# A change to a kernel

A Trainium2 kernel in raw Bass for eight cores. Each change is traced through the code before it is run; then its result is given, and at the end why.

## The inputs

The reference program's inputs, by name, type and shape, before any split over the cores:

~~~text
L0_attn_hidden_states: float32 [4, 2048, 4096]
L0_attn_Wq: float32 [4096, 4096]
L0_attn_Wk: float32 [4096, 1024]
L0_attn_Wv: float32 [4096, 1024]
L0_attn_Wo: float32 [4096, 4096]
L0_ffn_gate_qweight: int32 [4096, 1376]
L0_ffn_gate_scales: float32 [32, 11008]
L0_ffn_gate_qzeros: int32 [32, 1376]
L0_ffn_up_qweight: int32 [4096, 1376]
L0_ffn_up_scales: float32 [32, 11008]
L0_ffn_up_qzeros: int32 [32, 1376]
L0_ffn_down_qweight: int32 [11008, 512]
L0_ffn_down_scales: float32 [86, 4096]
L0_ffn_down_qzeros: int32 [86, 512]
~~~

## The kernel

This version passes the check below. Parts that the changes do not touch are left out, as marked.

~~~python
import numpy as np
from contextlib import ExitStack
import concourse.bass as bass
import concourse.mybir as mybir
from concourse.bass_utils import run_bass_kernel_spmd
F32 = mybir.dt.float32
BF16 = mybir.dt.bfloat16
I32 = mybir.dt.int32
I16 = mybir.dt.int16
ALU = mybir.AluOpType
AF = mybir.ActivationFunctionType
AX = mybir.AxisListType
# ... lines 13 to 19 left out
EPS = 1e-5
NEG = -30000.0
SCALE = float(1.0 / np.sqrt(np.float64(D)))
GROUPS = ([("V", 0, False), ("K", 0, False), ("K", 1, False), ("V", 1, False),
# ... lines 24 to 26 left out
TILES = ([(g, t) for t0 in (0, 4) for g in (0, 1) for t in range(t0, t0 + 4)]
         + [(g, t) for g in range(2, len(GROUPS)) for t in range(8)])
NT = len(TILES)
RING = 13
TILES += [(g, t) for g in range(len(GROUPS), len(GROUPS) + 8) for t in range(8)]
K_LIST = [i for i in range(NT) if GROUPS[TILES[i][0]][0] == "K"]
V_LIST = [i for i in range(NT) if GROUPS[TILES[i][0]][0] == "V"]
Q_LIST = [i for i in range(NT) if GROUPS[TILES[i][0]][0] == "Q"]
E_LIST = [i for i in range(NT) if GROUPS[TILES[i][0]][0] != "V"]
KT_LIST = [i for i in K_LIST if GROUPS[TILES[i][0]][2] or TILES[i][1] == 7]
KN = {i: n for n, i in enumerate(K_LIST)}
VN = {i: n for n, i in enumerate(V_LIST)}
QN = {i: n for n, i in enumerate(Q_LIST)}
EN = {i: n for n, i in enumerate(E_LIST)}
KTN = {i: n for n, i in enumerate(KT_LIST)}
BN = {i: n + 1 for n, i in enumerate(i for i in range(NT) if i not in QN)}
NB = len(BN)
ST_SLOT = {i: 15 + n if n < 8 else i + 1 for n, i in enumerate(V_LIST[:16])}
NG = len(GROUPS) + 8
# ... lines 46 to 57 left out
        return (80 + w // 4) * 16 + (w % 4) * 4 + kt - 80
    return (84 + w // 8) * 16 + (w % 8) * 2 + kt - 84
def down_tile_at(f):
    k = -(-(f - 4) * 5 // 12)
    return k if 4 <= f and k < 32 and 4 + k * 12 // 5 == f else None
# ... lines 63 to 68 stand in the diff
    def __init__(self):
        self.n = 0
    def next(self):
        self.n += 1
        return self.n
def build_program():
# ... lines 75 to 78 left out
    def dint(name, shape, dty):
        return nc.dram_tensor(name, shape, dty, kind="Internal").ap()
# ... lines 81 to 90 left out
    c_U = din("c_U", [128, 128], F32)
    c_cmask = din("c_cmask", [128, 128], F32)
    c_maskN = din("c_maskN", [128, 384], F32)
    c_maskF = din("c_maskF", [128, 384], F32)
# ... lines 95 to 101 stand in the diff
    h_sp = dint("h_sp", [2, 128, NF, 512], BF16)
    BASE = 16512
    XT, RG, R2, WW = BASE, BASE + 65536, BASE + 118784, BASE + 184320
    def sb(name, shape, dty, off):
        return nc.alloc_sbuf_tensor_at(name, shape, dty, offset=off)
    xt = [sb("xt0", [128, 32, 512], BF16, XT), sb("xt1", [128, 32, 512], BF16, XT + 32768)]
    oT = [sb("oT0", [128, 8, 4, 512], BF16, XT), sb("oT1", [128, 8, 4, 512], BF16, XT + 32768)]
    x1T = [sb("x1T0", [128, 32, 512], BF16, XT), sb("x1T1", [128, 32, 512], BF16, XT + 32768)]
    hb = [sb("hb0", [128, 35, 512], BF16, RG + 17408), sb("hb1", [128, 16, 512], BF16, RG),
          sb("hb2", [128, 35, 512], BF16, R2)]
    yrow = [sb(f"yrow{i}", [128, 4096], F32, XT + 16384 * i) for i in range(4)]
    P0 = XT + 49152
# ... lines 114 to 120 stand in the diff
    ring = [sb(f"ring{i}", [128, 4, 512], BF16, RG + 4096 * i) for i in range(RING)]
    ly = ([sb(f"ly{i}", [128, 512], F32, R2 + 58368 + 2048 * i) for i in range(3)]
          + [sb(f"ly{i}", [128, 512], F32, WW + 23808 + 2048 * (i - 3)) for i in range(3, 5)]
          + [sb(f"ly{i}", [128, 512], F32, RG + 40960 + 2048 * (i - 5)) for i in range(5, NLY)])
# ... lines 125 to 139 left out
    el_m = sb("el_m", [128, 512], F32, R2 + 58880)
# ... lines 141 to 147 left out
    wd.append(sb("wd3", [128, 4, 8, 128], BF16, WW + 6912))
    wst = sb("wst", [128, 93, 128], BF16, RG + 17408)
    dpk = [sb("dpk0", [128, 93, 16], I32, R2 + 59136), sb("dpk1", [128, 93, 16], I32, RG + 41216)]
    ident = sb("ident", [128, 128], BF16, WW)
    Uc = sb("Uc", [128, 128], F32, WW + 256)
# ... lines 153 to 159 stand in the diff
    cos = sb("cos", [128, 9, 64], F32, WW + 6912)
    sin = sb("sin", [128, 9, 64], F32, WW + 9216)
    sqr = [sb(f"sqr{i}", [128, 512], BF16, WW + 11520 + 1024 * i) for i in range(2)]
    qtr = [sb(f"qtr{i}", [128, 512], BF16, WW + 13568 + 1024 * i) for i in range(2)]
    ek = [sb(f"ek{i}", [128, 512], F32, WW + 15616 + 2048 * i) for i in range(2)]
    ga = [sb(f"ga{i}", [128, 512], F32, WW + 19712 + 2048 * i) for i in range(2)]
    Ts = sb("Ts", [128, 8, 128], F32, WW + 23808)
    xr = [sb(f"xr{i}", [128, 512], F32, WW + 6912 + 2048 * i) for i in range(2)]
    junk = [sb(f"junk{i}", [128, 512], BF16, WW + 11520 + 1024 * i) for i in range(4)]
    junk2 = [sb(f"junk2{i}", [128, 512], BF16, WW + 19712 + 1024 * i) for i in range(4)]
    Y = [sb(f"Y{i}", [128, 512], F32, WW + 15616 + 2048 * i) for i in range(4)]
    ss = [sb(f"ss{i}", [128, 2, 128], F32, WW + 3840 + 1024 * i) for i in range(2)]
    hst = [sb(f"hst{i}", [128, 512], BF16, WW + 6912 + 1024 * i) for i in range(4)]
    SG = [sb(f"SG{i}", [128, 512], F32, WW + 11520 + 2048 * i) for i in range(2)]
    dss = [sb(f"dss{i}", [128, 7, 128], BF16, WW + 19712 + 1792 * i) for i in range(2)]
    X1 = ([sb(f"X1{i}", [128, 512], F32, WW + 15616 + 2048 * i) for i in range(2)]
          + [sb(f"X1{i}", [128, 512], F32, WW + 23808 + 2048 * (i - 2)) for i in range(2, 4)])
    st = sb("st", [128, 2, 8, 8], F32, WW + 27904)
    lnp = [sb(f"lnp{i}", [128, 8, 7], F32, WW + 3072 + 256 * i) for i in range(2)]
    ps = es.enter_context(nc.psum_tensor("ps", [128, 8, 512], F32))
    def bank(i):
        return ps[:, i, :]
# ... lines 182 to 189 stand in the diff
    pe_T, pe_S, pe_PB, pe_VB, pe_O = (sem(n) for n in ("pe_T", "pe_S", "pe_PB", "pe_VB", "pe_O"))
    pe_x1, pe_gu, pe_dn, pe_wd = (sem(n) for n in ("pe_x1", "pe_gu", "pe_dn", "pe_wd"))
    dv_step, dv_bank, dv_nm, dv_ko, dv_sk = (sem(n) for n in ("dv_step", "dv_bank", "dv_nm", "dv_ko", "dv_sk"))
    dv_skT, dv_halo, dv_Tp, dv_T, dv_snm = (sem(n) for n in ("dv_skT", "dv_halo", "dv_Tp", "dv_T", "dv_snm"))
    dv_sq, dv_q, dv_PT, dv_P = (sem(n) for n in ("dv_sq", "dv_q", "dv_PT", "dv_P"))
    dv_eps, dv_st, dv_row, dv_te = sem("dv_eps"), sem("dv_st"), sem("dv_row"), sem("dv_te")
    dv_pk, dv_ws, dv_h = (sem(n) for n in ("dv_pk", "dv_ws", "dv_h"))
    dv_dpk, dv_wd, dv_y2, dv_st2, dv_out = (sem(n) for n in ("dv_dpk", "dv_wd", "dv_y2", "dv_st2", "dv_out"))
    ac_step, ac_e, ac_l, ac_enG, ac_G = (sem(n) for n in ("ac_step", "ac_e", "ac_l", "ac_enG", "ac_G"))
    ac_se, ac_qT, ac_PTp, ac_Sb = (sem(n) for n in ("ac_se", "ac_qT", "ac_PTp", "ac_Sb"))
    ac_O, ac_sq, ac_row, ac_te, ac_sg, ac_x1, ac_sq2, ac_out = (
        sem(n) for n in ("ac_O", "ac_sq", "ac_row", "ac_te", "ac_sg", "ac_x1", "ac_sq2", "ac_out"))
    ac_st, ac_st2 = sem("ac_st"), sem("ac_st2")
    d_c, d_cb = sem("d_c"), sem("d_cb")
    d_xp = [sem(f"d_xp{i}") for i in range(8)]
# ... lines 205 to 211 stand in the diff
    d_yst = [sem(f"d_yst{i}") for i in range(4)]
    d_ly = [sem(f"d_ly{i}") for i in range(NLY)]
    d_pk, d_ss = [sem("d_pk0"), sem("d_pk1")], [sem("d_ss0"), sem("d_ss1")]
    d_hst = [sem(f"d_hst{i}") for i in range(4)]
    d_hb = [sem(f"d_hb{i}") for i in range(len(HP))]
    d_dpk, d_dss = [sem("d_dpk0"), sem("d_dpk1")], [sem("d_dss0"), sem("d_dss1")]
    d_x1 = [sem(f"d_x1{i}") for i in range(4)]
    d_wst, d_wd = sem("d_wst"), [sem(f"d_wd{i}") for i in range(4)]
    d_out0, d_out1 = sem("d_out0"), sem("d_out1")
# ... lines 221 to 223 left out
    def kind(i):
        return GROUPS[TILES[i][0]][0] if 0 <= i < NT else None
    def main(i):
        return GROUPS[TILES[i][0]][2]
    def col(i):
# ... lines 229 to 239 stand in the diff
            if i >= 8:
                t.wait_ge(ac_G, KN[i])
                nq = sum(1 for q in Q_LIST if q < i)
                if nq:
                    t.wait_ge(dv_snm, nq)
            t.matmul(bank(i if i < 8 else 3), Uc[:], ga[i % 2][:], start=True, stop=True).then_inc(pe_G, 1)
        def dense_mm(i, c, b):
            g, tt = TILES[i]
            w_ = ring[(8 * g + c) % RING] if g else first_w[c]
            for j in range(4 * c, 4 * c + 4):
                if i >= NT:
                    x = oT[tt // 4][:, c, tt % 4, (j % 4) * 128:(j % 4 + 1) * 128]
                else:
                    x = (xt if main(i) else xp)[tt // 4][:, j, (tt % 4) * 128:(tt % 4 + 1) * 128]
                mm = t.matmul(bank(b), x, w_[:, j % 4, :], start=(j == 0), stop=(j == 31))
            return mm
        def dense(i):
            g, tt = TILES[i]
# ... lines 258 to 264 stand in the diff
                t.wait_ge(dv_bank, BN[i - 2])
            for c in range(8):
                if tt == 0:
                    n = 8 * g + c
                    t.wait_ge(d_ring[n % RING], 16 * ring_use(n))
                if i == 32:
                    t.wait_ge(d_xp[c], 32)
                elif i == 36:
                    t.wait_ge(d_xm1[c], 32)
                if i in (NT, NT + 4) and c == 0:
                    t.wait_ge(d_oT[tt // 4], 112)
                if NT <= i < NT + 8 and c == 7:
                    t.wait_ge(ac_O, 57 + tt)
                mm = dense_mm(i, c, i % 2)
                if i >= 8 * NG - 4 and c % 2 == 0:
                    row_quarter(4 * (i - 8 * NG + 4) + c // 2)
                if c == 7:
                    mm.then_inc(pe_dense, 1)
                elif tt == 7:
                    mm.then_inc(pe_w, 1)
        def key_transposes(i):
            n = KTN[i]
            src = ko if main(i) else None
# ... lines 288 to 291 left out
            if main(i):
                t.wait_ge(dv_ko, KN[i] + 1)
# ... lines 294 to 296 left out
            for h in range(4):
                mm = t.transpose(TBb[:, 512 + h * 128:512 + (h + 1) * 128],
                                 sqr[i % 2][:, h * 128:(h + 1) * 128], ident[:])
                if src is not None:
                    mm = t.transpose(TBb[:, h * 128:(h + 1) * 128],
                                     src[:, tok(i), h * 128:(h + 1) * 128], ident[:])
            mm.then_inc(pe_KT, 1)
        def state_sum(i):
            n, tt = VN[i], tok(i)
            t.wait_ge(dv_ko, n + 1)
            t.wait_ge(ac_G, 4)
            t.wait_ge(dv_bank, BN[i])
# ... lines 309 to 311 left out
            for h in range(4):
                mm = t.matmul(ps[:, 6, h * 128:(h + 1) * 128], ko_p[:, tt, h * 128:(h + 1) * 128],
                              v_[:, h * 128:(h + 1) * 128], start=True, stop=True)
            mm.then_inc(pe_D, 1)
        def q_transposes(i):
# ... lines 317 to 322 left out
            for h in range(4):
                mm = t.transpose(TBb[:, 512 + h * 128:512 + (h + 1) * 128],
                                 sqr[i % 2][:, h * 128:(h + 1) * 128], ident[:])
            for h in range(4):
                mm = t.transpose(TBb[:, h * 128:(h + 1) * 128],
                                 qtr[i % 2][:, h * 128:(h + 1) * 128], ident[:])
            mm.then_inc(pe_T, 1)
        def scores(i):
            n, tt = QN[i], tok(i)
            if n % 32 == 0:
                t.wait_ge(dv_halo, col(i) // 4 + 1)
                t.wait_ge(ac_G, 16 + 8 * (col(i) // 4 + 1))
# ... lines 335 to 339 left out
            for h in range(4):
                mm = t.matmul(ps[:, 3 + h // 2, (h % 2) * 192:(h % 2 + 1) * 192],
                              sqT[n % 2][:, h * 128:(h + 1) * 128],
                              skT[:, col(i) % 4, tt * 128:tt * 128 + 192], start=True, stop=True)
            mm.then_inc(pe_S, 1)
        def weights_T(i):
            n, tt, kv = QN[i], tok(i), col(i) % 4
            t.matmul(bank(5), koT[:, kv, tt * 128:(tt + 1) * 128], qT[n % 3][:], start=True, stop=True)
            t.wait_ge(dv_P, n + 1)
            for h in range(4):
                mm = t.matmul(ps[:, 5, h * 128:(h + 1) * 128], Pm[n % 2][:, h, 128:256], ident[:],
                              start=False, stop=True, skip_group_check=True)
            mm.then_inc(pe_PB, 1)
            for h in range(4):
                mm = t.matmul(ps[:, 6, h * 64:(h + 1) * 64], Pm[n % 2][:, h, 0:128], ident[:, 0:64],
                              start=True, stop=True)
            if tt < 7:
                if n // 8 * 7 + tt:
                    t.wait_ge(dv_T, n // 8 * 7 + tt)
                mm = t.matmul(ps[:, 4, 384:512], ko[:, tt, kv * 128:(kv + 1) * 128],
                              vv[:, tt, kv * 128:(kv + 1) * 128], start=True, stop=True)
            mm.then_inc(pe_VB, 1)
        def outputs(i):
            n, tt, kv = QN[i], tok(i), col(i) % 4
            t.wait_ge(dv_PT, n + 1)
            t.wait_ge(ac_PTp, n + 1)
            t.matmul(bank(7), vv[:, tt, kv * 128:(kv + 1) * 128], PT[n % 2][:], start=True, stop=True)
            vp = vh[:, col(i) // 4, :] if tt == 0 else vv[:, tt - 1, :]
            t.matmul(bank(7).rearrange("p (h q) -> p h q", h=4)[:, :, 0:64],
                     vp[:, kv * 128:(kv + 1) * 128], PTp[n % 2][:],
                     start=False, stop=True, skip_group_check=True)
            t.matmul(bank(7), Sb[n % 2][:], qT[n % 3][:], start=False, stop=True,
                     skip_group_check=True).then_inc(pe_O, 1)
        def post(i):
# ... lines 374 to 385 left out
            if kind(i - 1) == "K" and i > 12:
                gsum(i - 1)
            if kind(i - 1) == "Q":
                q_transposes(i - 1)
        def row_quarter(n):
# ... lines 391 to 396 left out
            tb = ps[:, 4 + q, :].bitcast(BF16)
            for j in range(8):
                mm = t.transpose(tb[:, j * 128:(j + 1) * 128],
                                 xrow[r % 4][:].rearrange("t a b -> t (a b)")
                                 .rearrange("t (p j) -> t j p", j=32)[:, 8 * q + j, :], ident[:])
            mm.then_inc(pe_x1, 1)
        for c in range(8):
            t.wait_ge(d_xp[c], 16)
            t.wait_ge(d_xm1[c], 16)
            for i in range(8):
                if i == 4:
                    t.wait_ge(d_ring[(8 + c) % RING], 16)
                mm = dense_mm(i, c, i)
                if c == 7:
                    mm.then_inc(pe_dense, 1)
        for c in range(8):
            if c % 2 == 0:
                t.wait_ge(d_xq[c // 2], 16)
            for i in range(8, 12):
                if c == 0:
                    t.wait_ge(dv_bank, BN[i - 8])
# ... lines 418 to 431 stand in the diff
            b = 2 * ((u + 1) % 4)
            t.wait_ge(dv_ws, f + 1)
            if u < 3:
                t.wait_ge(dv_te, (8, 15, 16)[u])
                t.wait_ge(ac_te, (8, 15, 16)[u])
            elif u == 3:
                t.wait_ge(dv_bank, NB + 64)
            for mat in range(2):
# ... lines 440 to 444 left out
                for kt in range(32):
                    if u == 0 and kt % 4 == 2:
                        row_quarter(16 + 8 * mat + kt // 4)
                    mm = t.matmul(bank(b + mat), ws[f % 4][:, mat * 33 + kt, :], x1T[half][:, kt, :],
                                  start=(kt == 0), stop=(kt == 31))
                mm.then_inc(pe_gu, 1)
        def down_mm(G, tt, c, kt):
            return t.matmul(bank(down_bank(G, tt)), hb_at(kt, kt + 1)[:, 0, tt * 128:(tt + 1) * 128],
                            wd[(11 * G + c) % 4][:, :, kt - CH[c][0], :], start=(kt == 0), stop=(kt == NF - 1))
# ... lines 454 to 460 stand in the diff
                    if G % 8 == 0:
                        for n, piece in enumerate(HP):
                            if piece[0] == kt:
                                t.wait_ge(d_hb[n], 16 * (G // 8 + 1))
                    for tt in range(4):
                        if kt == 0 and G < 2:
                            t.wait_ge(dv_h, 169 + 2 * G + tt // 2)
                        elif kt == 0:
                            t.wait_ge(dv_y2, 4 * (G - 2) + tt + 1)
                        mm = down_mm(G, tt, c, kt)
                        if kt == NF - 1:
                            mm.then_inc(pe_dn, 1)
# ... lines 473 to 479 stand in the diff
                for kt in range(*CH[c]):
                    mm = down_mm(15, tt, c, kt)
            mm.then_inc(pe_dn, 1)
    def dve_program(v):
        step = Count()
        def heads(b):
            return bank(b).rearrange("p (h d) -> p h d", h=4)
        def stat_of(what, i):
# ... lines 488 to 493 stand in the diff
            tt = tok(i) if main(i) else 8
            src = heads(bank_of(i))
            cs = cos[:, tt, :].unsqueeze(1).broadcast_to([128, 8, 64])
            sn = sin[:, tt, :].unsqueeze(1).broadcast_to([128, 4, 64])
            dst = Bb[:].rearrange("p (h d) -> p h d", h=4)
            v.wait_ge(d_c, 48)
            v.tensor_tensor(out=Ab[:].rearrange("p (e d) -> p e d", e=8),
                            in0=bank(bank_of(i)).rearrange("p (e d) -> p e d", e=8), in1=cs, op=ALU.mult)
# ... lines 502 to 504 left out
        def rope_sum(i):
            Ab, Bb = (A_m, B_m) if main(i) else (A_p, B_p)
            return v.tensor_tensor(out=sqr[i % 2][:], in0=Ab[:], in1=Bb[:], op=ALU.add)
        def k_front(i):
            if i not in KTN:
                negmax(i).then_inc(dv_nm, 1)
                return
            negmax(i)
            if KTN[i]:
                v.wait_ge(dv_sk, KTN[i])
            rope_products(i).then_inc(dv_nm, 1)
        def k_gate(i):
            if i in KTN:
# ... lines 518 to 520 left out
                v.wait_ge(dv_nm, EN[i] + 1)
                rope_sum(i).then_inc(dv_sk, 1)
            v.wait_ge(ac_l, KN[i] + 1)
            v.scalar_tensor_tensor(out=ga[i % 2][:], in0=bank(bank_of(i)), scalar=0.0, in1=ga[i % 2][:],
                                   op0=ALU.min, op1=ALU.subtract).then_inc(dv_bank, 1)
        def k_norm(i):
            n = KN[i]
            v.wait_ge(ac_e, EN[i] + 1)
# ... lines 529 to 532 left out
            dst = ko if main(i) else ko_p
            if 8 <= n < 16:
                v.wait_ge(pe_D, n - 7)
            for h in range(4):
                s = slice(h * 128, (h + 1) * 128)
                ins = v.scalar_tensor_tensor(out=dst[:, tok(i), s], in0=ek[i % 2][:, s],
                                             scalar=stat[:, 2, i % 2, h:h + 1], in1=ga[i % 2][:, s],
                                             op0=ALU.mult, op1=ALU.mult)
            ins.then_inc(dv_ko, 1)
        def k_evac(i):
# ... lines 543 to 546 left out
            if main(i):
                v.tensor_copy(out=koT[:, :, tok(i) * 128:(tok(i) + 1) * 128], in_=dec)
                v.tensor_copy(out=skT[:, :, 64 + tok(i) * 128:64 + (tok(i) + 1) * 128],
                              in_=rot).then_inc(dv_skT, 1)
            else:
                kc = col(i)
                v.tensor_copy(out=skTh[:, kc * 4:kc * 4 + 4, :], in_=rot[:, :, 64:128]).then_inc(dv_skT, 1)
        def halo(kc):
            v.wait_ge(dv_skT, 2)
            if kc:
                v.wait_ge(pe_S, 32)
            v.tensor_copy(out=skT[:, :, 0:64], in_=skTh[:, kc * 4:kc * 4 + 4, :]).then_inc(dv_halo, 1)
        def v_evac(i):
            n, tt = VN[i], tok(i)
            v.wait_ge(pe_dense, i + 1)
            if main(i):
# ... lines 563 to 565 left out
            elif tt == 7:
# ... lines 567 to 571 left out
            v.tensor_scalar(out=dst, in0=bank(bank_of(i)), scalar1=0.5, scalar2=0.0,
                            op0=ALU.mult, op1=ALU.add).then_inc(dv_bank, 1)
        def pre_state(i):
            n, tt, kc = VN[i], tok(i), VN[i] // 8
            v.wait_ge(pe_D, n + 1)
            if tt == 0:
                v.tensor_copy(out=Ts[:, kc * 4:kc * 4 + 4, :], in_=heads(6)).then_inc(dv_Tp, 1)
                return
            v.wait_ge(d_el[kc], 16 * tt)
# ... lines 581 to 587 stand in the diff
        def s_mask(i):
            n = QN[i]
            mk = maskF if tok(i) == 0 else maskN
            v.wait_ge(pe_S, n + 1)
            if n:
                v.wait_ge(ac_se, n)
            for b in range(2):
                ins = v.scalar_tensor_tensor(
                    out=sws[:, 2 * b:2 * b + 2, :].rearrange("p h c -> p (h c)"),
                    in0=ps[:, 3 + b, 0:384], scalar=SCALE, in1=mk[:], op0=ALU.mult, op1=ALU.add)
            ins.then_inc(dv_step, 1)
# ... lines 599 to 603 left out
        def s_norm(i):
# ... lines 605 to 608 left out
            for h in range(4):
                ins = v.tensor_scalar(out=Pm[n % 2][:, h, 64:256], in0=Pm[n % 2][:, h, 64:256],
                                      scalar1=stat[:, 5, i % 2, h:h + 1], scalar2=0.0,
                                      op0=ALU.mult, op1=ALU.add)
            ins.then_inc(dv_P, 1)
# ... lines 614 to 621 left out
        def q_sum(i):
# ... lines 623 to 625 left out
            v.wait_ge(dv_nm, EN[i] + 1)
            rope_sum(i).then_inc(dv_sq, 1)
        def q_norm(i):
            n = QN[i]
            kv = col(i) % 4
            v.wait_ge(ac_e, EN[i] + 1)
            v.reciprocal(out=stat_of(2, i), in_=stat_of(1, i)).then_inc(dv_step, 1)
            v.wait_ge(dv_step, step.next())
            v.wait_ge(ac_G, 16 + 8 * (col(i) // 4 + 1))
            for h in range(4):
                s = slice(h * 128, (h + 1) * 128)
                ins = v.scalar_tensor_tensor(out=qtr[i % 2][:, s], in0=ek[i % 2][:, s],
                                             scalar=stat[:, 2, i % 2, h:h + 1],
                                             in1=eG[:, tok(i), kv * 128:(kv + 1) * 128],
                                             op0=ALU.mult, op1=ALU.mult)
            ins.then_inc(dv_q, 1)
        def state(i):
            n = QN[i]
            kv = col(i)
            v.wait_ge(pe_VB, n + 1)
            v.wait_ge(ac_Sb, n + 1)
            if tok(i):
                v.wait_ge(dv_T, n // 8 * 7 + tok(i))
            v.wait_ge(d_el[kv // 4], 128)
            v.wait_ge(d_el[2 + kv // 4], 128)
            v.scalar_tensor_tensor(out=Ts[:, kv, :], in0=Ts[:, kv, :], scalar=el_before(i),
                                   in1=ps[:, 4, 384:512], op0=ALU.mult, op1=ALU.add).then_inc(dv_T, 1)
        def q_slot(i):
# ... lines 654 to 671 left out
            if kind(i - 3) == "Q" and tok(i - 3) < 7:
                state(i - 3)
        v_evac(0)
        v_evac(1)
# ... lines 676 to 689 stand in the diff
            v_evac(i)
        k_norm(7)
        for i in range(12, NT):
            if kind(i) == "V":
                v_evac(i)
            if kind(i) == "K":
                k_front(i)
# ... lines 697 to 706 left out
            if i == 34:
                v.wait_ge(d_cb, 64)
                halo(0)
                for b in range(2):
                    ins = v.memset(Pm[b][:, :, 0:64], 0.0)
            if i == 84:
                halo(1)
        def dq(f, p):
            b, z = f % 4, f % 2
            w16 = ws[b][:].bitcast(I16)
            if p < 4:
# ... lines 718 to 725 left out
                ins = v.tensor_scalar(out=w16[:, :, p * 32:(p + 1) * 32],
# ... lines 727 to 729 left out
                if p == 3:
                    ins.then_inc(dv_pk, 1)
            elif p < 6:
# ... lines 733 to 738 left out
            else:
# ... lines 740 to 743 left out
                ins = v.tensor_tensor(out=ws[b][:, j0:j0 + 16, :], in0=w16[:, j0:j0 + 16, :],
                                      in1=ss[z][:, m, :].unsqueeze(1).broadcast_to([128, 16, 128]),
                                      op=ALU.mult)
                if p == 9:
                    ins.then_inc(dv_ws, 1)
        def row_var(p, r, done, sums):
            z = lnp[p]
# ... lines 751 to 758 left out
        def row_pieces(r):
# ... lines 760 to 762 left out
            for g in (0, 2, 4, 5, 6):
                n = 7 * r + g
                v.wait_ge(d_ly[n % NLY], 16 * (n // NLY + 1))
                ins = v.tensor_scalar(out=xrow[r % 4][:, 4 * g:4 * g + 4, :].rearrange("p a b -> p (a b)"),
                                      in0=ly[n % NLY][:], scalar1=lnp[0][:, r, 2:3],
                                      scalar2=lnp[0][:, r, 4:5], op0=ALU.add, op1=ALU.mult)
            ins.then_inc(dv_row, 1)
        def row_evac(r):
            for q in (0, 2):
                v.wait_ge(pe_x1, 4 * r + q + 1)
# ... lines 773 to 785 stand in the diff
                v.wait_ge(d_yst[w % 4], 16 * (w // 4))
# ... lines 787 to 804 stand in the diff
            row_evac(r)
        def h_mult(u):
            v.wait_ge(ac_sg, u + 1)
            v.wait_ge(pe_gu, 2 * u + 2)
            if u >= 4:
                v.wait_ge(d_hst[u % 4], 16 * (u // 4))
            v.tensor_tensor(out=hst[u % 4][:], in0=bank(2 * ((u + 1) % 4) + 1), in1=SG[u % 2][:],
                            op=ALU.mult).then_inc(dv_h, 1)
        def dq_down(k):
# ... lines 814 to 821 left out
            for p in range(4):
                ins = v.tensor_scalar(out=w16[:, :, p * 32:(p + 1) * 32], in0=dpk[b][:].bitcast(I16),
                                      scalar1=4 * p, scalar2=15,
                                      op0=ALU.logical_shift_right, op1=ALU.bitwise_and)
            ins.then_inc(dv_dpk, 1)
            v.wait_ge(dv_dpk, k + 1)
            for s, (k0, k1) in enumerate(SEG):
                ins = v.tensor_tensor(out=w16[:, k0:k1, :], in0=w16[:, k0:k1, :],
                                      in1=w16[:, 86 + s, :].unsqueeze(1).broadcast_to([128, k1 - k0, 128]),
                                      op=ALU.subtract)
            ins.then_inc(dv_step, 1)
            v.wait_ge(dv_step, step.next())
            v.wait_ge(d_dss[b], 16 * (k // 2 + 1))
            for s, (k0, k1) in enumerate(SEG):
                ins = v.tensor_tensor(out=wst[:, k0:k1, :], in0=w16[:, k0:k1, :],
                                      in1=dss[b][:, s, :].unsqueeze(1).broadcast_to([128, k1 - k0, 128]),
                                      op=ALU.mult)
            ins.then_inc(dv_wd, 1)
# ... lines 840 to 851 left out
                    dq(f + 2, p)
            if f >= 3 and f + 3 < NF:
                for p in range(10):
                    dq(f + 3, p)
# ... lines 856 to 862 stand in the diff
            G, tt = z // 4, z % 4
            if z == 32:
                v.wait_ge(d_out0, 16 * 16)
            v.wait_ge(ac_x1, z + 1)
            v.wait_ge(pe_dn, z + 1)
            v.tensor_tensor(out=yrow[tt][:, 512 * (G % 8):512 * (G % 8) + 512], in0=bank(down_bank(G, tt)),
                            in1=X1[tt][:], op=ALU.add).then_inc(dv_y2, 1)
            if G == 15:
                row_var(1, 4 + tt, dv_st2, ac_sq2)
                out_rows(4 + tt)
            elif z == 31:
# ... lines 874 to 876 left out
    def act_program(a):
        step = Count()
        def exps(i):
            a.wait_ge(dv_nm, EN[i] + 1)
            for h in range(4):
                s = slice(h * 128, (h + 1) * 128)
                ins = a.activation(out=ek[i % 2][:, s], in_=ps[:, bank_of(i), s], func=AF.Exp,
                                   bias=stat[:, 0, i % 2, h:h + 1], scale=1.0,
# ... lines 885 to 894 stand in the diff
            a.wait_ge(ac_step, step.next())
            a.activation(out=g[:], in_=g[:], func=AF.Ln, bias=1.0).then_inc(ac_l, 1)
        def k_decay(i):
            n = KN[i]
            G = bank(i if i < 8 else 3)
            a.wait_ge(pe_G, n + 1)
# ... lines 901 to 911 stand in the diff
            if n < 56:
                if n >= 2:
                    a.wait_ge(d_ost[n % 2], 16 * (n // 2))
                dst = ost[n % 2][:]
            else:
                if tt >= 4:
                    a.wait_ge(pe_dense, NT)
                dst = oT[tt // 4][:, 7, tt % 4, :]
            a.activation(out=dst, in_=bank(7), func=AF.Copy).then_inc(ac_O, 1)
# ... lines 921 to 929 left out
        def s_exps(i):
# ... lines 931 to 934 left out
            for h in range(4):
                ins = a.activation(out=Pm[n % 2][:, h, 64:256], in_=sws[:, h, :], func=AF.Exp,
                                   bias=stat[:, 3, i % 2, h:h + 1], scale=1.0,
                                   accum_out=stat[:, 4, i % 2, h:h + 1])
            ins.then_inc(ac_se, 1)
        def prev_evac(i):
# ... lines 941 to 944 left out
            a.activation(out=PTp[n % 2][:], in_=ps[:, 6, 0:256].rearrange("p (h q) -> p h q", h=4),
                         func=AF.Copy).then_inc(ac_PTp, 1)
        def state_bf(i):
            n, kv = QN[i], col(i)
            if n >= 2:
                a.wait_ge(pe_O, n - 1)
            a.wait_ge(d_el[kv // 4], 128)
            a.wait_ge(d_el[2 + kv // 4], 128)
            a.wait_ge(dv_Tp, 16)
            if tok(i):
                a.wait_ge(dv_T, n // 8 * 7 + tok(i))
            a.activation(out=Sb[n % 2][:], in_=Ts[:, kv, :], func=AF.Identity,
                         scale=el_before(i)).then_inc(ac_Sb, 1)
# ... lines 958 to 970 left out
        k_front(4)
        k_front(5)
        k_decay(4)
        k_front(6)
        k_decay(5)
        k_front(7)
        k_decay(6)
        k_decay(7)
        for i in range(12, NT):
            if kind(i - 1) == "K" and i > 12:
                k_decay(i - 1)
            if kind(i) == "K":
                k_front(i)
# ... lines 984 to 991 left out
        def row_std(p, r, var, done):
            z = lnp[p]
# ... lines 994 to 997 left out
            a.activation(out=z[:, r, 4:5], in_=z[:, r, 4:5], func=AF.Exp, scale=-0.5).then_inc(ac_step, 1)
# ... lines 999 to 1001 left out
        def row_pieces(r):
# ... lines 1003 to 1005 left out
            for g in (1, 3, 7):
# ... lines 1007 to 1009 left out
                ins = a.activation(out=xrow[r % 4][:, 4 * g:4 * g + 4, :].rearrange("p a b -> p (a b)"),
                                   in_=Y[r % 4][:] if g == 7 else ly[n % NLY][:], func=AF.Identity,
                                   scale=lnp[0][:, r, 4:5], bias=lnp[0][:, r, 5:6])
            ins.then_inc(ac_row, 1)
        def row_evac(r):
            for q in (1, 3):
                a.wait_ge(pe_x1, 4 * r + q + 1)
                a.activation(out=x1T[r // 4][:, 8 * q:8 * q + 8, r % 4 * 128:(r % 4 + 1) * 128],
                             in_=ps[:, 4 + q, :].bitcast(BF16).rearrange("p (j t) -> p j t", j=8),
                             func=AF.Copy).then_inc(ac_te, 1)
# ... lines 1020 to 1029 stand in the diff
                row_std(0, w - 56, dv_st, ac_st)
                row_pieces(w - 56)
        for r in range(4, 8):
            row_evac(r)
        for u in range(len(GU)):
# ... lines 1035 to 1037 left out
            a.activation(out=SG[u % 2][:], in_=bank(2 * ((u + 1) % 4)), func=AF.Silu).then_inc(ac_sg, 1)
        def residual(z):
            G, tt = z // 4, z % 4
            r = 4 * (G // 8) + tt
            a.wait_ge(d_x1[tt], 16 * (G + 1))
            a.activation(out=X1[tt][:], in_=X1[tt][:], func=AF.Identity,
                         scale=lnp[0][:, r, 4:5], bias=lnp[0][:, r, 5:6]).then_inc(ac_x1, 1)
        def out_rows(r):
# ... lines 1046 to 1052 stand in the diff
            residual(tt)
        for z in range(64):
            G, tt = z // 4, z % 4
            a.wait_ge(dv_y2, z + 1)
            sums(yrow[tt][:, 512 * (G % 8):512 * (G % 8) + 512], junk2, z, 4 * (G // 8) + tt, G % 8, ac_sq2)
            if G < 15:
                residual(z + 4)
            if G == 15:
                out_rows(4 + tt)
            elif z == 31:
                for r in range(4):
                    out_rows(r)
    def pool_program(g):
        def w_chunk(n):
            c = n % 8
            if n >= 8 + RING:
                g.wait_ge(pe_w if (n - RING) % 8 < 7 else pe_dense, w_freed(n - RING))
            g.dma_start(out=ring[n % RING][:] if n >= 8 else first_w[c][:],
                        in_=(wqkv[SLAB_OF[n // 8]] if n < NT else wo_t[n // 8 - 16])[:, 4 * c:4 * c + 4, :]
                        ).then_inc(d_ring[n % RING] if n >= 8 else d_xm1[c], 16)
# ... lines 1073 to 1087 left out
        for n in range(16, 8 * NG):
            w_chunk(n)
            if n == 20:
                g.wait_ge(pe_dense, 12)
                for c in range(4):
                    m_chunk(0, c)
            elif n == 25:
                for c in range(4, 8):
# ... lines 1096 to 1107 stand in the diff
            if k < 2:
                g.wait_ge(ac_row, 8)
                g.wait_ge(dv_row, 8)
                for b in range(4):
                    g.wait_ge(d_yst[b], 16 * 16)
# ... lines 1113 to 1117 left out
        for z in range(64):
            G, tt = z // 4, z % 4
            if G:
                g.wait_ge(dv_y2, z - 3)
            g.dma_start(out=X1[tt][:], in_=y_sp[4 * (G // 8) + tt][:, 512 * (G % 8):512 * (G % 8) + 512]
                        ).then_inc(d_x1[tt], 16)
            if z == 35:
                for r in range(4):
                    for j in (0, 2, 1, 3):
                        if j < 2:
# ... lines 1128 to 1135 stand in the diff
                y.wait_ge(dv_bank, NB + w - 1)
            y.dma_start(out=xr[w % 2][:], in_=x_res[w // 8][w % 8]).then_inc(d_xr[w % 2], 16)
        for dst, src in ((Uc, c_U), (cos, c_cos), (sin, c_sin)):
            y.dma_start(out=dst[:], in_=src).then_inc(d_c, 16)
        for i in range(NT + 4):
# ... lines 1141 to 1157 stand in the diff
                    y.wait_ge(ac_O, q + 1)
                    y.dma_start(out=o_sp[q // 8][q % 8 // 4][:, q % 4, :],
                                in_=ost[q % 2][:]).then_inc(d_ost[q % 2], 16)
            if i in (124, 128):
# ... lines 1162 to 1166 left out
                y.wait_ge(pe_dense, i)
                y.wait_ge(d_ost[0], 16 * 28)
                y.wait_ge(d_ost[1], 16 * 28)
                for kv in range(7):
                    y.dma_start(out=oT[half][:, kv, :, :], in_=o_sp[kv][half]).then_inc(d_oT[half], 16)
# ... lines 1172 to 1186 left out
        for w in range(64):
            y.wait_ge(dv_bank, NB + w + 1)
            y.dma_start(out=y_sp[w % 8][:, 512 * (w // 8):512 * (w // 8) + 512],
                        in_=Y[w % 4][:]).then_inc(d_yst[w % 4], 16)
# ... lines 1191 to 1197 left out
            elif w == 52:
# ... lines 1199 to 1201 left out
            elif w == 55:
                y.wait_ge(pe_dense, 8 * NG - 8)
                for n in range(5, NLY):
                    ly_load(n)
            elif w >= 56:
# ... lines 1207 to 1228 left out
        def wd_load(q):
            G, (k0, k1) = q // 11, CH[q % 11]
            if q >= 4:
# ... lines 1232 to 1234 left out
                else:
                    y.wait_ge(pe_wd, p // 11 * 10 + p % 11 + 1)
            y.dma_start(out=wd[q % 4][:, :, 0:k1 - k0, :],
                        in_=wd_sp[4 * (G % 8):4 * (G % 8) + 4, :, k0:k1, :].rearrange("k p t n -> p k t n")
# ... lines 1239 to 1245 left out
        for f in range(2, NF):
# ... lines 1247 to 1261 left out
            elif f == 83:
# ... lines 1263 to 1267 left out
            elif f == 84:
# ... lines 1269 to 1286 left out
                        hb_load(1, n)
        for r in range(4, 8):
            for j in (0, 2, 1, 3):
                if j < 2:
# ... lines 1291 to 1298 stand in the diff
        with nc.Block() as blk:
            blk.tensor(pe_program)
            blk.vector(dve_program)
            blk.scalar(act_program)
# ... lines 1303 to 1387 left out
~~~

## The check

Each version is built for the chip and then run in the instruction-level simulator with its race detector on. The run must end, and the outputs must be finite and agree with the reference within bounds. A version can fail by a data race, a semaphore race, a deadlock, NaN or inf, wrong values, a read of memory that it has not written, or a refusal by the build. The simulator fills memory that was never written with NaN and refuses most reads of bytes that still belong to an earlier tile.

## Change 1, to the kernel above

~~~diff
--- before.py
+++ after.py
@@ -63,6 +63,7 @@
 CH = [(8 * c, min(8 * c + 8, NF)) for c in range(11)]
 HP = [(0, 8), (8, 16), (16, 24), (24, 32), (32, 35), (35, 40), (40, 48), (48, 51), (51, 56), (56, 64),
       (64, 72), (72, 80), (80, 86)]
+OUT_AT = [0, 1280, 2560, 3328, 4096]
 def ring_use(n):
     return n // RING + (1 if n % RING >= 8 else 0)
 class Count:
@@ -95,7 +96,6 @@
     c_cos = din("c_cos", [128, 9, 64], F32)
     c_sin = din("c_sin", [128, 9, 64], F32)
     out = nc.dram_tensor("out", [M, 4096], F32, kind="ExternalOutput").ap()
-    e_sp = dint("e_sp", [2, 2, 8, 512], F32)
     o_sp = dint("o_sp", [7, 2, 128, 4, 512], BF16)
     y_sp = dint("y_sp", [8, 128, 4096], F32)
     wd_sp = dint("wd_sp", [32, 128, NF, 128], BF16)
@@ -114,7 +114,8 @@
     ko_p = sb("ko_p", [128, 8, 512], BF16, P0)
     A_p = sb("A_p", [128, 512], F32, P0 + 10240)
     B_p = sb("B_p", [128, 512], F32, P0 + 12288)
-    el_p = sb("el_p", [128, 512], F32, P0 + 14336)
+    el_p = ([sb(f"el_p{i}", [128, 512], F32, XT + 32768 + 2048 * i) for i in range(4)]
+            + [sb("el_p4", [128, 512], F32, P0 + 14336)])
     vr = ([sb(f"vr{i}", [128, 512], BF16, P0 + 8192 + 1024 * i) for i in range(2)]
           + [sb(f"vr{i}", [128, 512], BF16, XT + 40960 + 1024 * i) for i in range(2, 7)])
     first_w = [sb(f"first_w{i}", [128, 4, 512], BF16, XT + 4096 * i) for i in range(8)]
@@ -153,7 +154,7 @@
     cmask = sb("cmask", [128, 128], BF16, WW + 768)
     maskN = sb("maskN", [128, 384], BF16, WW + 1024)
     maskF = sb("maskF", [128, 384], BF16, WW + 1792)
-    el = sb("el", [128, 2, 2, 4, 8], F32, WW + 3072)
+    el = sb("el", [128, 2, 2, 8, 4], F32, WW + 3072)
     stat = sb("stat", [128, 6, 2, 4], F32, WW + 3584)
     skTh = sb("skTh", [128, 8, 64], BF16, WW + 3840)
     vh = sb("vh", [128, 2, 512], BF16, WW + 4864)
@@ -182,8 +183,12 @@
     TBb = ps[:, 2, :].bitcast(BF16)
     def down_bank(G, tt):
         return (4 * (G % 2) + 2 + tt) % 8
+    def in_block(i):
+        return NT + 8 <= i < 8 * NG - 8
     def bank_of(i):
-        return i if i < 8 else (i - 8 if i < 12 else i % 2)
+        if i < 12:
+            return i % 8
+        return 4 * (i // 4 % 2) + i % 4 if in_block(i) else i % 2
     def sem(name):
         return es.enter_context(nc.semaphore(name))
     pe_dense, pe_w, pe_G, pe_KT, pe_D = (sem(n) for n in ("pe_dense", "pe_w", "pe_G", "pe_KT", "pe_D"))
@@ -205,7 +210,7 @@
     d_xq = [sem(f"d_xq{i}") for i in range(4)]
     d_xm1 = [sem(f"d_xm1{i}") for i in range(8)]
     d_ring = [sem(f"d_ring{i}") for i in range(RING)]
-    d_elst, d_el = sem("d_elst"), [sem(f"d_el{i}") for i in range(4)]
+    d_el = [sem(f"d_el{i}") for i in range(4)]
     d_ost = [sem("d_ost0"), sem("d_ost1")]
     d_oT = [sem("d_oT0"), sem("d_oT1")]
     d_xr = [sem("d_xr0"), sem("d_xr1")]
@@ -229,11 +234,13 @@
         return GROUPS[TILES[i][0]][1]
     def tok(i):
         return TILES[i][1]
+    def el_row(n):
+        return el_m if n >= 16 else el_p[n % 5 if n < 8 else 4]
     def el_before(i):
         kv = col(i)
         if tok(i) == 0:
-            return el[:, 0, kv // 4, kv % 4, 7:8]
-        return el[:, 1, kv // 4, kv % 4, tok(i) - 1:tok(i)]
+            return el[:, 0, kv // 4, 7, kv % 4:kv % 4 + 1]
+        return el[:, 1, kv // 4, tok(i) - 1, kv % 4:kv % 4 + 1]
     def pe_program(t):
         def gsum(i):
             t.wait_ge(dv_bank, BN[i])
@@ -258,7 +265,7 @@
             if i < 14:
                 t.wait_ge(dv_bank, BN[i - 4])
             elif i >= NT + 2:
-                t.wait_ge(dv_bank, NB + i - NT - 1)
+                t.wait_ge(dv_bank, NB + i - NT - (1 if i >= 8 * NG - 6 or i < NT + 8 else 7))
             elif kind(i - 2) == "Q":
                 t.wait_ge(ac_e, EN[i - 2] + 1)
             else:
@@ -418,14 +425,33 @@
                 mm = dense_mm(i, c, i - 8)
                 if c == 7:
                     mm.then_inc(pe_dense, 1)
-            if c % 2 == 1:
+            if c in (2, 3, 5, 7):
                 t.wait_ge(d_c, 48)
-                gsum(4 + c // 2)
+                gsum(4 + (2, 3, 5, 7).index(c))
         for i in range(12, NT):
             dense(i)
             post(i)
+        def wo_block(i0):
+            for i in range(i0, i0 + 4):
+                if i >= NT + 16:
+                    t.wait_ge(dv_bank, NB + i - NT - 7)
+                elif i % 4 < 2 and i < NT + 12:
+                    t.wait_ge(dv_bank, NB + 7 + i % 4)
+            for c in range(8):
+                if i0 % 8 == 0:
+                    n = i0 + c
+                    t.wait_ge(d_ring[n % RING], 16 * ring_use(n))
+                for i in range(i0, i0 + 4):
+                    mm = dense_mm(i, c, bank_of(i))
+                    if c == 7:
+                        mm.then_inc(pe_dense, 1)
+                    elif i % 8 == 7:
+                        mm.then_inc(pe_w, 1)
         for i in range(NT, 8 * NG):
-            dense(i)
+            if not in_block(i):
+                dense(i)
+            elif i % 4 == 0:
+                wo_block(i)
             if i < NT + 4:
                 post(i)
         for u, (f, half) in enumerate(GU):
@@ -454,7 +480,7 @@
         for G in range(16):
             for c, (k0, k1) in enumerate(CH):
                 q = 11 * G + c
-                if G == 15 and c >= 8:
+                if G == 15 and c >= 7:
                     continue
                 t.wait_ge(d_wd[q % 4], 16 * (q // 4 + 1))
                 for kt in range(k0, k1):
@@ -473,7 +499,7 @@
                         elif kt == k1 - 1 and tt == 3:
                             mm.then_inc(pe_wd, 1)
         for tt in range(4):
-            for c in range(8, 11):
+            for c in range(7, 11):
                 q = 11 * 15 + c
                 if tt == 0:
                     t.wait_ge(d_wd[q % 4], 16 * (q // 4 + 1))
@@ -488,6 +514,8 @@
             return stat[:, what, i % 2, :]
         def negmax(i):
             v.wait_ge(pe_dense, i + 1)
+            if 5 < i < 8:
+                v.wait_ge(ac_e, EN[i - 2] + 1)
             return v.tensor_reduce(out=stat_of(0, i), in_=heads(bank_of(i)), axis=AX.X, op=ALU.max, negate=True)
         def rope_products(i):
             Ab, Bb = (A_m, B_m) if main(i) else (A_p, B_p)
@@ -581,7 +609,7 @@
             v.wait_ge(dv_Tp, n)
             for h in range(4):
                 ins = v.scalar_tensor_tensor(out=Ts[:, kc * 4 + h, :], in0=Ts[:, kc * 4 + h, :],
-                                             scalar=el[:, 0, kc, h, tt - 1:tt],
+                                             scalar=el[:, 0, kc, tt - 1, h:h + 1],
                                              in1=ps[:, 6, h * 128:(h + 1) * 128],
                                              op0=ALU.mult, op1=ALU.add)
             ins.then_inc(dv_Tp, 1)
@@ -676,14 +704,14 @@
         v_evac(2)
         k_front(4)
         v_evac(3)
+        k_front(5)
         k_gate(4)
-        k_front(5)
         k_gate(5)
+        k_front(6)
         k_norm(4)
-        k_front(6)
+        k_front(7)
         k_gate(6)
         k_norm(5)
-        k_front(7)
         k_gate(7)
         k_norm(6)
         for i in range(8, 12):
@@ -773,13 +801,12 @@
                 v.tensor_copy(out=x1T[r // 4][:, 8 * q:8 * q + 8, r % 4 * 128:(r % 4 + 1) * 128],
                               in_=ps[:, 4 + q, :].bitcast(BF16).rearrange("p (j t) -> p j t", j=8)
                               ).then_inc(dv_te, 1)
-        for b in range(2):
-            ins = v.memset(lnp[b][:, :, 6:7], EPS)
-        ins.then_inc(dv_eps, 1)
         for w in range(64):
             i = NT + w
             if w < 4:
                 q_slot(i)
+            if w >= 60:
+                row_evac(w - 60)
             v.wait_ge(pe_dense, i + 1)
             v.wait_ge(d_xr[w % 2], 16 * (w // 2 + 1))
             if w >= 4:
@@ -787,18 +814,20 @@
                 v.wait_ge(ac_sq, w - 3)
             if w >= 60:
                 v.wait_ge(ac_row, w - 59)
-            v.tensor_tensor(out=Y[w % 4][:], in0=bank(i % 2), in1=xr[w % 2][:],
+            v.tensor_tensor(out=Y[w % 4][:], in0=bank(bank_of(i)), in1=xr[w % 2][:],
                             op=ALU.add).then_inc(dv_bank, 1)
             if w == 5:
                 v.wait_ge(pe_O, 64)
                 v.wait_ge(ac_O, 64)
                 v.wait_ge(d_ost[0], 16 * 28)
                 v.wait_ge(d_ost[1], 16 * 28)
+                v.wait_ge(ac_Sb, 64)
+                for b in range(2):
+                    ins = v.memset(lnp[b][:, :, 6:7], EPS)
+                ins.then_inc(dv_eps, 1)
             if 8 <= w < 28:
                 dq((w - 8) // 10, (w - 8) % 10)
             if w >= 56:
-                if w >= 60:
-                    row_evac(w - 60)
                 row_var(0, w - 56, dv_st, ac_sq)
                 row_pieces(w - 56)
         for r in range(4, 8):
@@ -856,7 +885,7 @@
         def out_rows(r):
             v.wait_ge(ac_st2, r + 1)
             for j in range(2):
-                y_ = yrow[r % 4][:, 1024 * j:1024 * j + 1024]
+                y_ = yrow[r % 4][:, OUT_AT[j]:OUT_AT[j + 1]]
                 v.tensor_scalar(out=y_, in0=y_, scalar1=lnp[1][:, r, 2:3], scalar2=lnp[1][:, r, 4:5],
                                 op0=ALU.add, op1=ALU.mult).then_inc(dv_out, 1)
         for z in range(64):
@@ -885,10 +914,10 @@
                                    accum_out=stat[:, 1, i % 2, h:h + 1])
             ins.then_inc(ac_e, 1)
         def k_front(i):
+            if KN[i] >= 2:
+                a.wait_ge(dv_ko, KN[i] - 1)
             exps(i)
             g = ga[i % 2]
-            if KN[i] >= 2:
-                a.wait_ge(dv_ko, KN[i] - 1)
             a.activation(out=g[:], in_=bank(bank_of(i)), func=AF.Abs).then_inc(ac_step, 1)
             a.wait_ge(ac_step, step.next())
             a.activation(out=g[:], in_=g[:], func=AF.Exp, scale=-1.0).then_inc(ac_step, 1)
@@ -901,11 +930,11 @@
             a.activation(out=ga[i % 2][:], in_=G, func=AF.Exp, scale=-1.0).then_inc(ac_enG, 1)
             if main(i):
                 a.activation(out=eG[:, tok(i), :], in_=G, func=AF.Exp)
-            row = el_m if main(i) else el_p
-            if n:
-                a.wait_ge(d_elst, 16 * n)
-            a.activation(out=row[96:128, :], in_=ps[96:128, i if i < 8 else 3, :],
-                         func=AF.Exp).then_inc(ac_G, 1)
+            m = n - 5 if n < 8 else (4 if n == 8 else n - 1)
+            if m >= 0 and n != 16:
+                a.wait_ge(d_el[m // 8], 16 * (m % 8 + 1))
+            a.activation(out=el_row(n)[96:128, :].rearrange("p (d h) -> p h d", h=4), in_=ps[96:128, i if i < 8 else 3, :]
+                         .rearrange("p (h d) -> p h d", h=4), func=AF.Exp).then_inc(ac_G, 1)
         def o_evac(i):
             n, tt = QN[i], tok(i)
             a.wait_ge(pe_O, n + 1)
@@ -1020,10 +1049,10 @@
         for w in range(64):
             if w < 4:
                 q_slot(NT + w)
+            if w >= 60:
+                row_evac(w - 60)
             a.wait_ge(dv_bank, NB + w + 1)
             sums(Y[w % 4][:], junk, w, w % 8, w // 8, ac_sq)
-            if w >= 60:
-                row_evac(w - 60)
             if w == 56:
                 a.wait_ge(dv_eps, 1)
             if w >= 56:
@@ -1046,7 +1075,7 @@
             row_std(1, r, dv_st2, ac_st2)
             a.wait_ge(ac_st2, r + 1)
             for j in range(2, 4):
-                y_ = yrow[r % 4][:, 1024 * j:1024 * j + 1024]
+                y_ = yrow[r % 4][:, OUT_AT[j]:OUT_AT[j + 1]]
                 a.activation(out=y_, in_=y_, func=AF.Identity, scale=lnp[1][:, r, 4:5],
                              bias=lnp[1][:, r, 5:6]).then_inc(ac_out, 1)
         for tt in range(4):
@@ -1096,12 +1125,12 @@
                     m_chunk(0, c)
             elif n == 34:
                 g.wait_ge(pe_D, 8)
+                g.wait_ge(d_el[0], 128)
                 for c in range(4):
                     m_chunk(1, c)
             elif n == 44:
                 g.wait_ge(dv_Tp, 16)
-                g.wait_ge(ac_G, 16)
-                g.wait_ge(d_elst, 16 * 16)
+                g.wait_ge(d_el[1], 128)
                 for c in range(4, 8):
                     m_chunk(1, c)
         def scales(k):
@@ -1128,8 +1157,9 @@
                             g.wait_ge(dv_out, 2 * r + j + 1)
                         else:
                             g.wait_ge(ac_out, 2 * r + j - 1)
-                        g.dma_start(out=out[128 * r:128 * r + 128, 1024 * j:1024 * j + 1024],
-                                    in_=yrow[r][:, 1024 * j:1024 * j + 1024]).then_inc(d_out0, 16)
+                        g.wait_ge(pe_wd, 80 + 2 * r + (0, 2, 1, 3).index(j) // 2)
+                        g.dma_start(out=out[128 * r:128 * r + 128, OUT_AT[j]:OUT_AT[j + 1]],
+                                    in_=yrow[r][:, OUT_AT[j]:OUT_AT[j + 1]]).then_inc(d_out0, 16)
     def sp_program(y):
         def xr_load(w):
             if w >= 2:
@@ -1141,17 +1171,12 @@
             if kind(i - 1) == "K":
                 k = i - 1
                 n = KN[k]
-                row = el_m if main(k) else el_p
                 y.wait_ge(ac_G, n + 1)
-                y.dma_start(out=e_sp[n // 16][n // 8 % 2][tok(k):tok(k) + 1, :],
-                            in_=row[127:128, :]).then_inc(d_elst, 16)
-                y.wait_ge(d_elst, 16 * (n + 1))
                 if n % 8:
                     y.wait_ge(d_el[n // 8], 16 * (n % 8))
-                with nc.allow_non_contiguous_dma(reason="a column of decays for each head"):
-                    y.dma_start(out=el[:, n // 16, n // 8 % 2, :, tok(k):tok(k) + 1],
-                                in_=e_sp[n // 16][n // 8 % 2][tok(k):tok(k) + 1, :]
-                                .rearrange("t (h d) -> d h t", h=4)).then_inc(d_el[n // 8], 16)
+                with nc.allow_non_contiguous_dma(reason="a row's decays to the partitions"):
+                    y.dma_start(out=el[:, n // 16, n // 8 % 2, tok(k), :],
+                                in_=el_row(n)[127:128, :]).then_inc(d_el[n // 8], 16)
             if kind(i - 4) == "Q":
                 q = QN[i - 4]
                 if q < 56:
@@ -1291,8 +1316,8 @@
                     y.wait_ge(dv_out, 2 * r + j + 1)
                 else:
                     y.wait_ge(ac_out, 2 * r + j - 1)
-                y.dma_start(out=out[128 * r:128 * r + 128, 1024 * j:1024 * j + 1024],
-                            in_=yrow[r - 4][:, 1024 * j:1024 * j + 1024]).then_inc(d_out1, 16)
+                y.dma_start(out=out[128 * r:128 * r + 128, OUT_AT[j]:OUT_AT[j + 1]],
+                            in_=yrow[r - 4][:, OUT_AT[j]:OUT_AT[j + 1]]).then_inc(d_out1, 16)
         y.wait_ge(d_out0, 16 * 16)
         y.wait_ge(d_out1, 16 * 16)
     with es:
~~~

### Trace

1. Hunks in order.
- `OUT_AT` cuts output rows at 0, 1280, 2560, 3328, 4096.
- `e_sp` and `d_elst` go; `el_p` becomes five rows, four of them at XT+32768..40960.
- `el` is reindexed to `[.., tok, h]`.
- `in_block`, `bank_of`, the dense wait and `wo_block` put tiles NT+8..8*NG-9 into four-bank blocks.
- `gsum(4..7)` moves to c = 2, 3, 5, 7.
- The last down group splits at c = 7.
- `negmax` gains an `ac_e` wait, K tiles 4..7 are reordered on Vector, and Scalar's `dv_ko` wait moves before `exps`.
- The EPS memset moves to w = 5, and `row_evac` moves before the add.
- `k_decay`, the Pool waits and the SP copy change to the direct `el` path; output stores gain a `pe_wd` wait.

2. Constants. Chunk indices and the K and Q counts (16+16 K, 64 Q, 32 V) give NT = 128. `NG = len(GROUPS) + 8` = 24, so 8*NG = 192. `in_block` is 136..183, twelve blocks.

3. Output cuts. Vector takes 1280+1280 columns and Scalar 768+768, 4096 in all. Both store sites use the same `OUT_AT` slices and keep the `dv_out` and `ac_out` waits, so each store covers exactly what its wait announces.

4. `el_p` slots. `el_row(n)` gives slots 0,1,2,3,4,0,1,2 for n = 0..7, slot 4 for 8..15, then `el_m`. n = 5 waits `d_el[0]` 16 (row 0 copied), n = 7 waits 48 (row 2), n = 8 waits 80 (row 4), n = 9 waits `d_el[1]` 16 (row 8), n = 17 waits `d_el[2]` 16 (row 16). n = 16 is the first writer of `el_m` and waits for nothing; its `pe_G` follows the earlier matmuls on the tensor queue, which the Trainium skill's PSUM page says complete in program order. Each reuse therefore follows the copy that read the slot.

5. Could those DMA counts be met by a later DMA? SP waits `d_el[n // 8], 16 * (n % 8)` before each copy, so only one is in flight per semaphore. The partial-count hazard of shared DMA semaphores does not arise.

6. Space of `el_p0..3`: `first_w` ends at XT+32768 and `vr2` begins at XT+40960, so 4×2048 bytes fit the gap. `xt1` later covers it; chunks 0..3 now wait `d_el[0], 128`. `el_p4` lies at XT+63488, in chunk 7, behind `d_el[1], 128`. Removing the Pool's `ac_G` wait loses nothing: SP waited on `ac_G` before each counted copy. At chunk 34 the ring only requires group 2 under way, and tile 15's decay needs group 2's chunks 16..23, already issued. No cycle.

7. Data order. Scalar writes through `"p (d h) -> p h d"`, so column d*4+h holds head h, lane d. The copy sends 512 flat elements of partition 127 to `[128, 4]`: partition d, column h. Readers use `el[:, 0, kv // 4, 7, kv % 4..]` and `el[:, 0, kc, tt - 1, h]`, which agree. The two DMA sides have shapes [1,512] and [128,4]; counts match, dim 0 is the partition on both and neither row is overrun. Whether the builder insists on equal shapes is not printed; this stays a residual risk.

8. Vector order for tiles 4..7: `k_front(6)` precedes `k_norm(4)`. Does negmax 6 overwrite `stat[:,0,0]` before exps(4) reads it? The `ac_e` wait (1 for tile 6, 2 for tile 7) closes it. Does exps(6) overwrite `stat[:,1,0]` or `ek[0]` before k_norm(4)? The moved `dv_ko` wait of 1 closes that.

9. Cycle test there. k_gate(4) follows ac_l 1 and raises `dv_bank` to 5; gsum(4) at c = 2 follows; Scalar decays tile 4; k_norm(4) raises `dv_ko`; Scalar's k_front(6) goes on, then k_decay(5). k_gate(6) needs k_front(6), k_norm(5) needs k_decay(5), k_front(7) needs dv_ko 2, k_gate(7) follows. Acyclic. In the later loop the wait only moves ahead of `exps`; part of Vector's loop is left out, but k_norm(i-2) itself needs `ac_e` and k_decay of its own tile and, for n = 8..15, `pe_D` n-7.

10. Banks in the blocks. Tile 136 uses banks 0..3, 140 uses 4..7, 144 uses 0..3. Tile 136 waits NB+7 (w = 6, tile 134, bank 0), tile 137 waits NB+8 (tile 135, bank 1). Banks 2..7 have no wait of their own: could attention readers remain? Vector at w = 5 waits `ac_O, 64` and `ac_Sb, 64` before w = 6 and 7, whose counts tile 137 awaits, and Vector's own reads precede. Closed before block 136 starts. Tile 144 waits NB+9 (w = 8, tile 136); tile 183, w = 55, waits NB+48 (w = 47, tile 175, same bank 7).

11. Leaving the blocks: 184 waits NB+49 (tile 176, bank 0), 185 waits NB+50, 186 waits NB+57 (tile 184). Vector can drain all of a finished block, so the eight-tile lag cannot deadlock. Ring waits use n = i0+c, equal to 8*g+c; `pe_w` still rises on tile 7 for c < 7, and `pe_dense` in tile order. Weight reuse counts are unchanged.

12. `row_evac(0)` now precedes the w = 60 add. It needs the quarters in dense(188), which waits NB+59 and the rows of w = 56; neither needs w = 60. It writes `x1T0` over `oT0`, whose last read is tile 187, earlier on PE than `pe_x1`. Banks 4..7 were read at w = 52..55, before row 0 was written. The internal waits of `row_quarter` are left out.

13. EPS memset: `lnp` overlaps `el`. At w = 5 every `state` has been issued on Vector, and `ac_Sb` 64 covers Scalar's scale reads and, since the last `state_bf` waits `dv_T` 56, Vector's reads in `state` too. `dv_eps` is awaited at w = 56. A clobber was the suspicion; the added wait removes it.

14. Last down group: q = 172..175 occupy slots 0..3. Their predecessors are c = 3..6 of G = 15, finished in the first loop, with `pe_wd` reaching 157. `pe_dn` still rises per tt.

15. Stores for r = 0..3 wait `pe_wd` 80..87. G = 0..7 gives 80 and G = 8 reaches 90. X1 for z = 35 is already issued, and Vector's `d_out0` wait at z = 32 sits behind G = 8's results, which do not need it. PE first needs y2 of G = 8 at G = 10. No cycle.

16. No printed access is left unordered. The riskiest new access is the blocks' use of banks 2..7, closed by `v.wait_ge(ac_O, 64)` through `dv_bank`; the remaining doubt is the [1,512] to [128,4] copy at build. A pass is forecast.

Verdict before the run: it passes the check (chance of passing: 80 in 100).

### Result

The version passed the check. It also gave the right result on a Trainium2 chip.

## Why change 1 passed

A near version read memory that it had not written, or went out of bounds:

~~~text
RuntimeError: Attempt to read data for sbuf tensor el_151 (id: 114) accessed memory that's potentially conflicting with
  - lnp1_196 (line 106, 
~~~

From that version to this one:

~~~diff
--- before.py
+++ after.py
@@ -802,7 +802,4 @@
                               in_=ps[:, 4 + q, :].bitcast(BF16).rearrange("p (j t) -> p j t", j=8)
                               ).then_inc(dv_te, 1)
-        for b in range(2):
-            ins = v.memset(lnp[b][:, :, 6:7], EPS)
-        ins.then_inc(dv_eps, 1)
         for w in range(64):
             i = NT + w
@@ -825,4 +822,8 @@
                 v.wait_ge(d_ost[0], 16 * 28)
                 v.wait_ge(d_ost[1], 16 * 28)
+                v.wait_ge(ac_Sb, 64)
+                for b in range(2):
+                    ins = v.memset(lnp[b][:, :, 6:7], EPS)
+                ins.then_inc(dv_eps, 1)
             if 8 <= w < 28:
                 dq((w - 8) // 10, (w - 8) % 10)
~~~

The weak spot is the memory shared by `el` and `lnp`. `el` fills 512 bytes at `WW + 3072`. `lnp1` fills 8·7·4 = 224 bytes at `WW + 3328`, which is floats 0 to 55 of the 64-float half `el[:, 1]`. Its EPS cells are floats 7r+6: 6, 13, up to 55.

The last attention slots run inside the output loop: `q_slot(i)` for `w < 4` still calls `state` for tiles 125 (w = 0) and 126 (w = 1), tokens 5 and 6. The column is taken as 7, since `GROUPS` is left out. In the old layout those reads fell on floats 32+24+4 = 60 and 61, beyond `lnp1`, so the early memset was harmless. The new index `el[:, 1, kv // 4, tok(i) - 1, ...]` puts them at 51 and 55, and 55 is an EPS cell.

The near version kept the memset before the loop. Its message names `el` read against `lnp1`, which fits; the reading instruction is not named, but the only printed readers of `el[:, 1]` are `state` and `state_bf`, through `el_before`.

The passing version runs the memset at `w == 5`, after `v.wait_ge(ac_Sb, 64)`. The last `state_bf` waits `dv_T` 49+7 = 56, so that count also covers the final `state`. The overlap comes from the code, the refusal from the message.

The trace in hindsight. The forecast was right, and step 13 decided it: it saw that `lnp` overlaps `el` and named the added wait. It did not see that the new layout of `el` is what made the old place unsafe.

Step 6 is false at "`vr2` begins at XT+40960": the offset is 40960 + 1024·2 = 43008, so the four rows still fit. Step 15 is false at "sits behind G=8's results": `v.wait_ge(d_out0, 16 * 16)` stands before `v.wait_ge(pe_dn, z + 1)`; there is still no cycle. Step 16 ranked banks 2 to 7 as riskiest, while the near run broke at `el`.

The result settles step 7's doubt: the [1,512] to [128,4] copy builds. Steps 2, 9 and 12 rested partly on left-out lines.

To carry over. When a small table is reindexed in place and a later buffer shares its bytes, recompute which cells the last reads touch, and check that the later buffer's first write waits for those reads on every engine that makes them.
